# A change to a kernel

A Trainium2 kernel in raw Bass. Each change is traced through the code before it is run; then its result is given, and at the end why.

## The inputs

The reference program's inputs, by name, type and shape:

~~~text
L0_attn_x_bld: float32 [2, 1024, 128]
L0_attn_Wq: float32 [128, 16, 64]
L0_attn_Wkv_down: float32 [128, 32]
L0_attn_Wk_up: float32 [32, 16, 64]
L0_attn_Wv_up: float32 [32, 16, 64]
L0_attn_Wout: float32 [16, 64, 128]
L0_ffn_base_W: float32 [128, 128]
L0_ffn_base_b: float32 [128]
L0_ffn_shared_A: float32 [16, 128]
L0_ffn_shared_B: float32 [128, 16]
L0_ffn_routed_A: float32 [6, 16, 128]
L0_ffn_routed_B: float32 [6, 128, 16]
L0_ffn_router_W: float32 [6, 128]
L0_ffn_router_b: float32 [6]
L0_c: float32 [2, 128]
L0_wmod: float32 [128, 768]
L1_attn_in_proj_w: float32 [384, 128]
L1_attn_in_proj_b: float32 [384]
L1_attn_out_w: float32 [128, 128]
L1_attn_out_b: float32 [128]
L1_ffn_norm_w: float32 [128]
L1_ffn_w_macro: float32 [4, 128]
L1_ffn_w_micro: float32 [4, 2, 128]
L1_ffn_w1: float32 [8, 256, 128]
L1_ffn_w2: float32 [8, 128, 256]
L1_c: float32 [2, 128]
L1_wmod: float32 [128, 768]
~~~

## The kernel

This version passes the check below. Parts that the changes do not touch are left out, as marked.

~~~python
from contextlib import ExitStack
import numpy as np
import concourse.bass as bass
from concourse import mybir
F32 = mybir.dt.float32
F16 = mybir.dt.float16
BF16 = mybir.dt.bfloat16
ALU = mybir.AluOpType
ACT = mybir.ActivationFunctionType
AX = mybir.AxisListType
P = 128
B, L, D = 2, 1024, 128
T = B * L
NT = T // P
CH = 512
NC = T // CH
# ... lines 17 to 20 left out
NH, HD1, WIN, SHIFT = 8, 16, 64, 32
NGR, E1, F1 = 4, 8, 256
UP = 64.0
# ... lines 24 to 66 left out
UNITS = 2 * NC * E1
# ... lines 68 to 78 left out
def program(nc, a, out):
    with ExitStack() as ctx:
        def sb(name, shape, dt=F32):
            return ctx.enter_context(nc.sbuf_tensor(name, shape, dt))
        def sem(name):
            return ctx.enter_context(nc.semaphore(name))
        bank = [ctx.enter_context(nc.psum_tensor(f"bank{i}", [P, CH], F32)) for i in range(2)]
        stT = ctx.enter_context(nc.psum_tensor("stT", [P, 2, 2 * CH], F32))
        bankY = ctx.enter_context(nc.psum_tensor("bankY", [P, CH], F32))
        bankM = ctx.enter_context(nc.psum_tensor("bankM", [P, CH], F32))
# ... lines 89 to 107 left out
        NR = R0 * (E0 + 1)
# ... lines 109 to 119 left out
        head_of = sb("head_of", [P, NH])
        wv_eo = sb("wv_eo", [P, 2, NH // 2, 2 * HD1])
        bq_s = sb("bq_s", [P, 1])
        ga2 = sb("ga2", [P, B])
        ob_v = sb("ob_v", [P, 1])
# ... lines 125 to 131 stand in the diff
        wq_wo = sa("wq_wo", [P, H0, D])
        wk_wv = sa("wk_wv", [P, H0, C0])
        wqT, wo = wq_wo[0:HD0], wq_wo[HD0:P]
# ... lines 135 to 138 left out
        lat_hi = sa("lat_hi", [P, T], F16)
        lat = sa("lat", [97, T], F16)
        latO = sa("latO", [P, NT, C0])
        ones32 = sa("ones32", [P, C0])
        q_hi0 = sa("q_hi0", [P, NG // 2, L], F16)
        q_lo0 = sa("q_lo0", [P, NG // 2, L], F16)
        q_hi = [q_hi0[:], xc[:].bitcast(F16).rearrange("p (g t) -> p g t", t=L)]
        q_lo = [q_lo0[:], sq[:].bitcast(F16).rearrange("p (g t) -> p g t", t=L)]
        q_st = sa("q_st", [97, B * H0, L], F16)
# ... lines 148 to 153 left out
        neg_max = sa("neg_max", [GR * QB, P], F16)
# ... lines 155 to 166 left out
        wx = sb("wx", [P, NT, NR])
        wxT = sb("wxT", [NR, T])
        lowr = sb("lowr", [NR, 2, CH])
# ... lines 170 to 188 stand in the diff
            "c_loaded", "w_attn_loaded", "ident_step", "consts", "csil_step", "silu_ready", "mod_product",
            "gate_step", "x_turned", "xT_ready", "qk_product", "qk_ready", "vo_product", "vo_ready", "lat_product",
            "lat_hi", "lat_top", "lat_ready", "latO_product", "latO_ready", "q_product", "q_hi_ready", "q_lo_ready", "q_staged", "q_lo_later",
# ... lines 192 to 194 left out
        x_loaded = [sem(f"x_loaded{c}") for c in range(NC)]
        q_placed = [sem(f"q_placed{i}") for i in range(len(Q_LOTS))]
        N = {n: sem("n_" + n) for n in ("mean", "centred", "squared", "var", "ln", "rstd", "scaled", "h")}
        W = {n: sem("w_" + n) for n in (
            "small_loaded", "w12_loaded", "consts_b", "logits", "exp_in", "exp_out", "weights_ready",
            "wx_turned", "wxT_ready", "low_product", "low_ready", "ffn_product", "ffn_ready", "x_ffn",
            "prep", "bias_product", "k_product", "k_biased", "hwin_ready", "q_product", "v_product", "q_ready", "k_ready",
            "v_ready", "s_product", "max_ready",
            "sub_ready", "exp_ready", "p_turned", "pT_ready", "o_product", "inv_ready",
# ... lines 204 to 211 stand in the diff
        block = ctx.enter_context(nc.Block())
        def norm_count(k, name, v):
# ... lines 214 to 219 left out
        def need(eng, s, v):
            if not isinstance(v, int) or v > 0:
                eng.wait_ge(s, v)
        def windows(eng, body):
            def slot(j):
                body(j, lambda d: (j - d, (j - d) % 2) if 0 <= j - d < NT else None)
            for j in range(6):
                slot(j)
# ... lines 228 to 230 left out
            for j in range(NT, NT + LAST_STAGE):
                slot(j)
# ... lines 233 to 237 left out
        def need_low(eng, u):
            if u >= 0:
                eng.wait_ge(E["hid_lo_odd" if u % 2 else "hid_lo_even"], u // 2 + 1)
# ... lines 241 to 258 left out
        def _(sp):
            for c in range(NC):
                sp.dma_start(x_rows[:, 4 * c:4 * c + 4, :], x_dram[:, 4 * c:4 * c + 4, :]).then_inc(x_loaded[c], 16)
                if c == 0:
                    sp.dma_start(cT[:, 0, :], a["c0T"]).then_inc(S["c_loaded"], 16)
                    sp.dma_start(cT[:, 1, :], a["c1T"]).then_inc(S["c_loaded"], 16)
                if c == 1:
                    sp.dma_start(wmod[:, 0, :], a["wmod0"]).then_inc(S["c_loaded"], 16)
                    sp.dma_start(wmod[:, 1, :], a["wmod1"]).then_inc(S["c_loaded"], 16)
            sp.dma_start(wqT, a["wqT"]).then_inc(S["w_attn_loaded"], 16)
            sp.dma_start(wkT, a["wkT"]).then_inc(S["w_attn_loaded"], 16)
            sp.dma_start(wvT, a["wvT"]).then_inc(S["w_attn_loaded"], 16)
            sp.dma_start(wo, a["wo"]).then_inc(S["w_attn_loaded"], 16)
            for r in range(GR):
                sp.dma_start(wkv[:, r, :], a["wkv"]).then_inc(S["w_attn_loaded"], 16)
            for dst, name in ((bwT, "bwT"), (downT, "downT"), (up, "up"), (rw, "rw"), (bb, "bb"), (wqkv, "wqkv"),
                              (bqkv, "bqkv"), (owT, "owT"), (ob, "ob"), (nw, "nw"), (wrT, "wrT")):
                sp.dma_start(dst[:], a[name]).then_inc(W["small_loaded"], 16)
            sp.dma_start(rb[:], a["rb"].partition_broadcast(P)).then_inc(W["small_loaded"], 16)
            def place_queries(lot):
                g0, g1 = Q_LOTS[lot]
                sp.wait_ge(S["q_hi_ready"], 2 * g1)
                sp.wait_ge(*((S["q_lo_later"], 2 * g1 - 2) if lot else (S["q_lo_ready"], 2)))
                bq, g2, g3 = g0 // GR, g0 % GR, g0 % GR + g1 - g0
                for j in range(GR):
                    for row, src in ((0, q_hi), (C0, q_lo), (2 * C0, q_hi)):
                        sp.dma_start(q_st[row:row + C0, GR * g0 + j:GR * g1:GR, :],
                                     src[bq][C0 * j:C0 * j + C0, g2:g3, :]).then_inc(q_placed[lot], 16)
            place_queries(0)
            place_queries(1)
            for g in range(NG):
                sp.wait_ge(S["neg_max_ready"], g + 1)
                sp.dma_start(q_st[96:97, GR * g:GR * g + GR, :].rearrange("o j (i t) -> o (j i) t", t=P),
                             neg_max[:]).then_inc(S["max_placed"], 16)
# ... lines 293 to 300 stand in the diff
            sp.wait_ge(S["stored"], 16 * NC)
        @block.gpsimd
        def _(pool):
            pool.memset(identf[:], 0.0).then_inc(S["ident_step"], 1)
            pool.wait_ge(S["ident_step"], 1)
            pool.affine_select(out=identf[:], in_=identf[:], compare_op=ALU.not_equal, fill=1.0, base=0,
                               pattern=[[-1, P]], channel_multiplier=1).then_inc(S["ident_step"], 1)
# ... lines 308 to 313 left out
            pool.affine_select(out=identb[:], in_=identb[:], compare_op=ALU.not_equal, fill=1.0, base=0,
                               pattern=[[-1, P]], channel_multiplier=1).then_inc(S["consts"], 1)
            pool.affine_select(out=maskb[:], in_=maskb[:], compare_op=ALU.is_ge, fill=NEG, base=0,
                               pattern=[[-1, P]], channel_multiplier=1).then_inc(S["consts"], 1)
            pool.wait_ge(S["consts"], 4)
            pool.memset(lat[96:97, :], 1.0).then_inc(S["consts"], 1)
            pool.wait_ge(S["consts"], 5)
            pool.memset(ones32[:], 1.0).then_inc(S["consts"], 1)
# ... lines 322 to 344 stand in the diff
            wv = wqkv[:, 2 * D:3 * D].rearrange("p (n e k) -> p n e k", e=2, k=HD1)
            for e in range(2):
                pool.tensor_copy(wv_eo[:, e, :, e * HD1:(e + 1) * HD1], wv[:, :, e, :]).then_inc(W["pchain"], 1)
            def later_low(g, c):
                n, cs = 2 * g + c, slice(c * CH, (c + 1) * CH)
                pool.wait_ge(S["q_staged"], n - 1)
                pool.tensor_tensor(q_lo[g // GR][:, g % GR, cs], q_stage[n % 2], q_hi[g // GR][:, g % GR, cs],
                                   ALU.subtract).then_inc(S["q_lo_later"], 1)
            def normalise(g):
# ... lines 354 to 356 left out
                pool.tensor_tensor(y_n[:, g % 3, 1, :], y_raw[:, 1, :], ln_sum[:, 1, :], ALU.mult)\
                    .then_inc(S["y_n1_ready"], 1)
            def mask(t):
                for hs in (slice(0, 2), slice(2, 4)):
# ... lines 361 to 363 left out
                    pool.affine_select(out=tri, in_=tri, compare_op=ALU.is_ge, fill=0.0, base=0,
                                       pattern=[[0, 2], [1, P]], channel_multiplier=-1)\
# ... lines 366 to 377 left out
            for t in range(STEPS + 2):
# ... lines 379 to 383 left out
                if 0 <= pp < STEPS // 2:
                    add_pair(pp, slice(2 - 2 * (t % 2), 4 - 2 * (t % 2)))
# ... lines 386 to 392 stand in the diff
                if stage(2):
                    i, q = stage(2)
                    need(pool, W["v_product"], i - 1)
                    pool.sem_inc(S["pool_passed"], 1)
                    pool.tensor_copy(hwin[:, q, :], hT[:, bass.ds(i * P, P)]).then_inc(W["hwin_ready"], 1)
                if stage(0):
                    i, q = stage(0)
                    need(pool, W["s_product"], i - 1)
                    pool.sem_inc(S["pool_passed"], 1)
                    shape = [P, NH, WIN]
                    for w in range(2):
                        pool.tensor_tensor(kx[:, q, w],
                                           kT[:, bass.ds(i * P + w * WIN, WIN)].unsqueeze(1).broadcast_to(shape),
                                           head_of[:].unsqueeze(2).broadcast_to(shape), ALU.mult)\
                            .then_inc(W["k_ready"], 1)
            windows(pool, window)
            for u in range(1, UNITS, 2):
                pool.wait_ge(E["hid_hi"], u + 1)
                pool.tensor_tensor(hidh[:, u % HH, 1, :], hid[:, u % HB, :], hidh[:, u % HH, 0, :], ALU.subtract)\
                    .then_inc(E["hid_lo_odd"], 1)
        @block.tensor
        def _(pe):
            mm = pe.matmul
# ... lines 416 to 603 left out
            for i in range(NT):
                if i % 4 == 0:
                    pe.wait_ge(N["h"], norm_count(1, "h", i // 4 + 1))
                m = mm(bank[0][:, i * E0:(i + 1) * E0], hT[:, i * P:(i + 1) * P], rw[:], start=True, stop=True)
            m.then_inc(W["logits"], 1)
            lowb, outb = (bank[1], bankY), (bankM, bank[0])
            def low(c):
                if c >= 2:
                    pe.wait_ge(W["low_ready"], c - 1)
                mm(lowb[c % 2][0:NR, :], downT[:], hT[:, c * CH:(c + 1) * CH], start=True, stop=True)\
# ... lines 614 to 616 left out
            pe.wait_ge(W["weights_ready"], 1)
# ... lines 618 to 621 left out
            for c in range(NC):
                if c >= 2:
                    pe.wait_ge(W["ffn_ready"], c - 1)
                mm(outb[c % 2][:], bwT[:], hT[:, c * CH:(c + 1) * CH], start=True, stop=False)
                pe.wait_ge(W["low_ready"], c + 1)
                mm(outb[c % 2][:], up[:], lowr[:, c % 2, :], start=False, stop=True).then_inc(W["ffn_product"], 1)
# ... lines 628 to 634 stand in the diff
                pe.wait_ge(N["h"], norm_count(2, "h", (3, 3, h2_count, h2_count)[c]))
                need(pe, W["k_biased"], c - 1)
                mm((bankY, bankM)[c % 2][:], wqkv[:, D:2 * D], hT[:, c * CH:(c + 1) * CH], start=True, stop=True)\
                    .then_inc(W["k_product"], 1)
            def out_product(c):
# ... lines 640 to 642 left out
                mm(bank[c % 2][:], owT[:], oT[:, c * CH:(c + 1) * CH], start=True, stop=True)\
                    .then_inc(W["att_product"], 1)
            def window(j, stage):
                if stage(1):
# ... lines 647 to 649 left out
                    need(pe, W["sub_ready"], i - 1)
                    for w in range(2):
                        m = mm(quad[q][WIN * w:WIN * w + WIN, :], qw[:, q, WIN * w:WIN * w + WIN],
                               kx[:, q, w].rearrange("p h k -> p (h k)"), start=True, stop=True)
# ... lines 654 to 675 left out
                if stage(4):
# ... lines 677 to 681 left out
                    for w in range(2):
                        for r in range(NH // 2):
                            mm(o[32 * r:32 * r + 32, w * WIN:(w + 1) * WIN], vw[:, q, w, 32 * r:32 * r + 32],
                               pT[:, q, r * P + w * WIN:r * P + (w + 1) * WIN], start=True, stop=True)
                    for r in range(NH // 2):
                        m = mm(o[32 * r:32 * r + 32, P:2 * P], ones_eo[:], pT[:, q, r * P:(r + 1) * P],
# ... lines 688 to 697 left out
            def mean(c):
# ... lines 699 to 701 left out
                mm(quad[c % 2], mean_w[:], xT[:, c * CH:(c + 1) * CH], start=True, stop=True).then_inc(N["mean"], 1)
            def var(k, c):
                pe.wait_ge(N["squared"], norm_count(k, "squared", c + 1))
                if k < 5:
# ... lines 706 to 712 stand in the diff
                    to = bank[1][:]
# ... lines 714 to 720 stand in the diff
                m.then_inc(E["logits"], 1)
# ... lines 722 to 728 stand in the diff
            def turn_out(c):
                pe.wait_ge(x_final, c + 1)
                need(pe, S["out_rows"], c)
                for i in range(4):
                    m = pe.transpose(bankM[:, i * P:(i + 1) * P], xT[:, (4 * c + i) * P:(4 * c + i + 1) * P],
                                     identf[:])
                m.then_inc(S["out_turned"], 1)
            def first_product(u):
                q, e = u // E1, u % E1
                cs = slice(q % NC * CH, (q % NC + 1) * CH)
                if e == 0:
                    pe.wait_ge(E["xn_lo"], q + 1)
                need(pe, E["act"], u - 1)
                for f in range(2):
                    at = e * F1 + f * P
                    for t, (wp, xp) in enumerate(((0, 0), (0, 1), (1, 0))):
# ... lines 745 to 757 stand in the diff
                if e == 0:
                    need(pe, E["z"], q - 1)
                    if q in (3, 5):
                        pe.wait_ge(N["ln"], norm_count(5, "ln", q - 1))
                for n, (f, wp, hp) in enumerate([(f, *p) for f in range(2) for p in ((0, 0), (0, 1), (1, 0))]):
                    at = (2 * e + f) * P
                    m = mm(bank[q % 2][:], w2h[:, wp, at:at + P], hidh[:, u % HH, hp, f * CH:(f + 1) * CH],
                           start=(e == 0 and n == 0), stop=(e == E1 - 1 and n == 5))
# ... lines 766 to 774 left out
            logits(0, 0)
# ... lines 776 to 780 left out
            turn_weights(0, 1)
            pe.wait_ge(W["w_lo"], 2)
# ... lines 783 to 791 stand in the diff
                    var(5, 2 * h)
                    var(5, 2 * h + 1)
                if s == 4:
# ... lines 795 to 802 stand in the diff
                    turn_out(OUT_AT.index(u))
                second_product(u)
            turn_out(NC - 1)
        @block.scalar
        def _(act):
            A = nc.scalar.activation
            act.preload_act_table_set("natural_log_exp_and_others")
            act.wait_ge(S["c_loaded"], 64)
            A(csil[:, 0, :], cT[:].rearrange("p l b -> p (l b)"), ACT.Exp, scale=-1.0).then_inc(S["csil_step"], 1)
            for c in range(NC):
                act.wait_ge(S["x_turned"], c + 1)
                A(xT[:, c * CH:(c + 1) * CH], quad[c], ACT.Copy).then_inc(S["xT_ready"], 1)
            def norm(k, eps, centre):
                for i in range(NC + 1):
                    if i < NC:
                        cs = slice(i * CH, (i + 1) * CH)
                        act.wait_ge(N["centred"], norm_count(k, "centred", i + 1))
                        A(sq[:, cs], xc[:, cs], ACT.Square).then_inc(N["squared"], 1)
                    if i >= 1:
                        cs = slice((i - 1) * CH, i * CH)
                        act.wait_ge(N["var"], norm_count(k, "var", i))
                        A(rstd[:, cs], quad[2 + (i - 1) % 2], ACT.Ln, bias=epsc[:, eps:eps + 1]).then_inc(N["ln"], 1)
                        act.wait_ge(N["ln"], norm_count(k, "ln", i))
                        A(rstd[:, cs], rstd[:, cs], ACT.Exp, scale=-0.5).then_inc(N["rstd"], 1)
            norm(0, 0, True)
            act.wait_ge(S["qk_product"], 1)
            A(qk[:], bank[0][:], ACT.Copy, scale=HD0 ** -0.5).then_inc(S["qk_ready"], 1)
            def latents(c):
                act.wait_ge(S["lat_product"], c + 1)
                cs = slice(c * CH, (c + 1) * CH)
                A(lat_hi[:, cs], bank[c % 2][:], ACT.Copy).then_inc(S["lat_hi"], 1)
                A(lat[0:2 * C0, cs], bank[c % 2][0:2 * C0, :], ACT.Copy).then_inc(S["lat_top"], 1)
            def queries(g, c):
                n = 2 * g + c
                act.wait_ge(S["q_product"], n + 1)
                A(q_hi[g // GR][:, g % GR, c * CH:(c + 1) * CH], q_bank(n), ACT.Copy).then_inc(S["q_hi_ready"], 1)
                if n >= 2:
                    need(act, S["q_lo_later"], n - 3)
                    A(q_stage[n % 2], q_bank(n), ACT.Copy).then_inc(S["q_staged"], 1)
# ... lines 842 to 845 left out
            def exps(t, part):
# ... lines 847 to 853 left out
                for j in (2 * part, 2 * part + 1):
                    e = 4 * t + j
                    act.wait_ge(S["st_ready"], e + 1)
                    A(probs_of(t)[:, j, 0:width], bank[e % 2][:, 0:width], ACT.Exp).then_inc(S["exp_done"], 1)
            def move_y(g, c):
# ... lines 859 to 861 left out
                A(y_raw[:, c, :], bankY[:], ACT.Copy).then_inc(S["y_moved"], 1)
            def log_sum(g, c):
# ... lines 864 to 866 left out
                A(ln_sum[:, c, :], bankM[:], ACT.Ln).then_inc(S["ln_done"], 1)
            def inverse(g, c):
                act.wait_ge(S["ln_done"], 2 * g + c + 1)
                A(ln_sum[:, c, :], ln_sum[:, c, :], ACT.Exp, scale=-1.0).then_inc(S["inv_ready"], 1)
            def negate_max(g):
# ... lines 872 to 874 left out
                A(neg_max[:], quad[2][0:GR * QB, 0:P], ACT.Copy, scale=-1.0).then_inc(S["neg_max_ready"], 1)
# ... lines 876 to 896 left out
            norm(1, 0, True)
            act.wait_ge(W["exp_in"], 1)
# ... lines 899 to 905 stand in the diff
            outb = (bankM, bank[0])
            for c in range(NC):
# ... lines 908 to 910 left out
                A(ffn[:, c % 2, :], outb[c % 2][:], ACT.Identity, bias=bb[:]).then_inc(W["ffn_ready"], 1)
            norm(2, 0, True)
            act.wait_ge(W["prep"], 1)
            for c in range(NC):
                act.wait_ge(W["k_product"], c + 1)
                A(kT[:, c * CH:(c + 1) * CH], (bankY, bankM)[c % 2][:], ACT.Identity, bias=bqkv[:, 1:2])\
                    .then_inc(W["k_biased"], 1)
            def window(j, stage):
                if stage(2):
                    i, q = stage(2)
                    act.wait_ge(W["sub_ready"], i + 1)
                    need(act, W["p_turned"], i - 1)
                    A(pw[:, q], sub[:, q], ACT.Exp).then_inc(W["exp_ready"], 1)
# ... lines 924 to 929 left out
                if stage(3):
# ... lines 931 to 933 left out
                    A(pT[:, q], quad[2 + q][:], ACT.Copy).then_inc(W["pT_ready"], 1)
# ... lines 935 to 939 left out
            for c in range(NC):
# ... lines 941 to 943 left out
                A(ffn[:, c % 2, :], bank[c % 2][:], ACT.Identity, bias=ob_v[:]).then_inc(W["att_ready"], 1)
            def square(k, c):
# ... lines 946 to 951 left out
                cs = slice(c * CH, (c + 1) * CH)
                A(sq[:, cs], (xc if k == 3 else z)[:, cs], ACT.Square).then_inc(N["squared"], 1)
            def inv_root(k, c):
                cs = slice(c * CH, (c + 1) * CH)
                bank_v = quad[2 + c % 2] if k < 5 else (bankM, bank[1])[c % 2][:]
                act.wait_ge(N["var"], norm_count(k, "var", c + 1))
                A(rstd[:, cs], bank_v, ACT.Ln, bias=epsc[:, min(k, 4) - 3:min(k, 4) - 2]).then_inc(N["ln"], 1)
                act.wait_ge(N["ln"], norm_count(k, "ln", c + 1))
                A(rstd[:, cs], rstd[:, cs], ACT.Exp, scale=-0.5).then_inc(N["rstd"], 1)
            def xn_high(k, c):
                act.wait_ge(E["xn"], NC * k + c + 1)
                if k:
                    act.wait_ge(E["pre"], E1 * (c + 1))
                A(xnh[:, 0, c * CH:(c + 1) * CH], xc[:, c * CH:(c + 1) * CH], ACT.Copy).then_inc(E["xn_hi"], 1)
# ... lines 966 to 974 stand in the diff
                    .then_inc(S["out_rows"], 1)
            square(3, 0)
# ... lines 977 to 989 left out
            exp_logits(0, 0)
            square(4, 2)
# ... lines 992 to 1000 stand in the diff
                A(hid[:, u % HB, :], stT[:, u % 2, :], ACT.Silu, scale=1.0 / UP).then_inc(E["act"], 1)
            def hidden_high(u):
                act.wait_ge(E["hid_w"], u + 1)
                need(act, E["y"], u - HH + 1)
                A(hidh[:, u % HH, 0, :], hid[:, u % HB, :], ACT.Copy).then_inc(E["hid_hi"], 1)
            for u in range(UNITS + 2):
                k, h, s = next_half(u - AHEAD) if u < UNITS else (0, 0, -1)
# ... lines 1008 to 1015 left out
                    xn_high(k, 2 * h)
                    xn_high(k, 2 * h + 1)
# ... lines 1018 to 1024 stand in the diff
                    hidden_high(u - 2)
                if u < UNITS:
                    silu(u)
            rows_out(NC - 1)
        def add_ffn(dve, V, c):
            dve.wait_ge(W["ffn_ready"], c + 1)
            cs = slice(c * CH, (c + 1) * CH)
            V.scalar_tensor_tensor(out=xT[:, cs], in0=ffn[:, c % 2, :], scalar=mod[:, 0, 5, c // 2:c // 2 + 1],
                                   in1=xT[:, cs], op0=ALU.mult, op1=ALU.add).then_inc(W["x_ffn"], 1)
# ... lines 1034 to 1039 left out
        def _(dve):
# ... lines 1041 to 1052 left out
            def centre(k):
                for c in range(NC):
                    cs = slice(c * CH, (c + 1) * CH)
                    dve.wait_ge(N["mean"], norm_count(k, "mean", c + 1))
                    V.tensor_tensor(xc[:, cs], xT[:, cs], quad[c % 2], ALU.subtract).then_inc(N["centred"], 1)
# ... lines 1058 to 1069 left out
            def norm(k, l, sh, sc, shifted=False):
                if k:
                    centre(k)
                for c in range(NC):
# ... lines 1074 to 1076 left out
                    V.scalar_tensor_tensor(out=xc[:, cs], in0=xc[:, cs], scalar=mod[:, l, sc, b:b + 1],
                                           in1=rstd[:, cs], op0=ALU.mult, op1=ALU.mult).then_inc(N["scaled"], 1)
# ... lines 1079 to 1088 left out
            def queries(g, c):
# ... lines 1090 to 1092 left out
                V.tensor_tensor(q_lo[g // GR][:, g % GR, cs], q_bank(n), q_hi[g // GR][:, g % GR, cs],
                                ALU.subtract).then_inc(S["q_lo_ready"], 1)
# ... lines 1095 to 1099 left out
            V.tensor_copy(vo[:].rearrange("p g d -> p (g d)"), bankM[:]).then_inc(S["vo_ready"], 1)
            dve.wait_ge(S["latO_product"], 1)
            V.tensor_copy(latO[:], bankY[:].rearrange("p (n c) -> p n c", c=C0)).then_inc(S["latO_ready"], 1)
# ... lines 1103 to 1164 left out
            def top_two(x, w, tiny):
# ... lines 1166 to 1168 left out
                other = x.unsqueeze(2).broadcast_to([P, NT, n, n])
                own = x.unsqueeze(3).broadcast_to([P, NT, n, n])
                then(V.tensor_tensor(g, other, own, ALU.is_gt))
                then(V.tensor_tensor(q, other, own, ALU.is_equal))
                then(V.tensor_tensor(q, q, earlier[:, 0:n, 0:n].unsqueeze(1).broadcast_to([P, NT, n, n]), ALU.mult))
# ... lines 1174 to 1177 left out
                then(V.tensor_tensor(w, x, r, ALU.mult))
                s1 = st[:, 4, :, 0:1]
                then(V.tensor_reduce(s1, w.unsqueeze(2), AX.X, ALU.add))
                then(V.tensor_scalar(s1, s1, tiny, None, ALU.add))
                then(V.reciprocal(s1, s1))
                then(V.tensor_tensor(w, w, s1.broadcast_to([P, NT, n]), ALU.mult))
            norm(1, 0, 3, 4)
            dve.wait_ge(W["logits"], 1)
            l0 = lg[:, :, 0:E0]
            then(V.tensor_tensor(l0, bank[0][:, 0:NT * E0].rearrange("p (t e) -> p t e", e=E0),
                                 rb[:].unsqueeze(1).broadcast_to([P, NT, E0]), ALU.add))
# ... lines 1189 to 1195 stand in the diff
            V.tensor_copy(wx[:, :, R0:NR].rearrange("p t (e r) -> p t e r", r=R0),
                          wts[:, :, 0:E0].unsqueeze(3).broadcast_to([P, NT, E0, R0])).then_inc(W["weights_ready"], 1)
            lowb = (bank[1], bankY)
            for c in range(NC):
# ... lines 1200 to 1203 left out
                V.tensor_tensor(lowr[:, c % 2, :], lowb[c % 2][0:NR, :], wxT[:, c * CH:(c + 1) * CH], ALU.mult)\
# ... lines 1205 to 1208 left out
            then(V.tensor_scalar(bq_s[:], bqkv[:, 0:1], HD1 ** -0.5, None, ALU.mult))
            V.tensor_scalar(ga2[:], mod[:, 1, 2, :], 2.0, None, ALU.mult).then_inc(W["prep"], 1)
            norm(2, 1, 0, 1, shifted=True)
            dve.wait_ge(W["bias_product"], 1)
# ... lines 1213 to 1219 stand in the diff
                    i, q = stage(5)
                    dve.wait_ge(W["o_product"], i + 1)
                    o = (bankY, bankM)[q]
                    V.reciprocal(inv_w[:, q, :], o[:, P:2 * P]).then_inc(W["inv_ready"], 1)
                    dve.wait_ge(W["inv_ready"], i + 1)
                    V.tensor_tensor(oT[:, bass.ds(i * P, P)], o[:, 0:P], inv_w[:, q, :], ALU.mult)\
                        .then_inc(W["o_ready"], 1)
                if stage(1):
                    i, q = stage(1)
                    s4 = quad[q].rearrange("p (h k) -> p h k", h=NH)
# ... lines 1230 to 1232 left out
                    need(dve, W["exp_ready"], i - 1)
                    V.tensor_tensor(sub[:, q], s4, mx[:, q, :].unsqueeze(2).broadcast_to([P, NH, WIN]),
                                    ALU.subtract).then_inc(W["sub_ready"], 1)
            windows(dve, window)
            def add_attention(c):
                dve.wait_ge(W["att_ready"], c + 1)
                b = c // 2
                for to, at, m in shifted_pieces_back(c):
                    V.scalar_tensor_tensor(out=xT[:, to:to + m], in0=ffn[:, c % 2, at:at + m],
                                           scalar=ga2[:, b:b + 1], in1=xT[:, to:to + m], op0=ALU.mult,
                                           op1=ALU.add).then_inc(W["x_att"], 1)
            def centre_chunk(c):
                cs = slice(c * CH, (c + 1) * CH)
                dve.wait_ge(N["mean"], norm_count(3, "mean", c + 1))
                V.tensor_tensor(xc[:, cs], xT[:, cs], quad[c % 2], ALU.subtract).then_inc(N["centred"], 1)
            def modulate(c):
                cs, b = slice(c * CH, (c + 1) * CH), c // 2
                dve.wait_ge(N["rstd"], norm_count(3, "rstd", c + 1))
                V.scalar_tensor_tensor(out=xc[:, cs], in0=xc[:, cs], scalar=mod[:, 1, 4, b:b + 1],
                                       in1=rstd[:, cs], op0=ALU.mult, op1=ALU.mult).then_inc(N["scaled"], 1)
                dve.wait_ge(N["scaled"], norm_count(3, "scaled", c + 1))
                V.tensor_scalar(z[:, cs], xc[:, cs], mod[:, 1, 3, b:b + 1], None, ALU.add).then_inc(N["h"], 1)
            def rms(k, c):
                cs = slice(c * CH, (c + 1) * CH)
                dve.wait_ge(N["rstd"], norm_count(4 + k, "rstd", c + 1))
                V.scalar_tensor_tensor(out=xc[:, cs], in0=z[:, cs], scalar=nw[:], in1=rstd[:, cs],
                                       op0=ALU.mult, op1=ALU.mult).then_inc(E["xn"], 1)
            def xn_low(k, c):
# ... lines 1261 to 1273 stand in the diff
                    i.then_inc(W["dchain"], 1)
                dve.wait_ge(W["dchain"], chain2[0])
# ... lines 1276 to 1285 left out
            def route(k, h, step):
                if step == 0:
                    dve.wait_ge(E["logits"], 2 * k + h + 1)
                    both(V.tensor_copy(lgh, bankM[:, 0:HT * 12].rearrange("p (t e) -> p t e", e=12)))
                    lm, lu = lgh[:, :, 0:NGR], lgh[:, :, NGR:12].rearrange("p t (g e) -> p t g e", e=2)
                    both(V.tensor_reduce(stm, lm.unsqueeze(2), AX.X, ALU.max),
                         V.tensor_reduce(stu, lu, AX.X, ALU.max))
                    both(V.tensor_tensor(lm, lm, stm.broadcast_to([P, HT, NGR]), ALU.subtract))
                    V.tensor_tensor(lu, lu, stu.unsqueeze(3).broadcast_to([P, HT, NGR, 2]), ALU.subtract)\
                        .then_inc(E["exp_in"], 1)
                if step == 1:
                    dve.wait_ge(E["exp_out"], 2 * k + h + 1)
# ... lines 1298 to 1315 left out
                if step == 4:
# ... lines 1317 to 1320 left out
                    V.tensor_tensor(w4[:, :, :, 1], best, w4[:, :, :, 0], ALU.subtract)\
                        .then_inc(E["weights_ready"], 1)
            def add_mixed(q):
                cs = slice(q % NC * CH, (q % NC + 1) * CH)
                dve.wait_ge(E["y"], E1 * (q + 1))
                V.scalar_tensor_tensor(out=z[:, cs], in0=bank[q % 2][:], scalar=1.0 / UP, in1=z[:, cs],
                                       op0=ALU.mult, op1=ALU.add).then_inc(E["z"], 1)
            def final(c):
                cs = slice(c * CH, (c + 1) * CH)
                dve.wait_ge(E["z"], NC + c + 1)
                V.scalar_tensor_tensor(out=xT[:, cs], in0=z[:, cs], scalar=mod[:, 1, 5, c // 2:c // 2 + 1],
                                       in1=xT[:, cs], op0=ALU.mult, op1=ALU.add).then_inc(x_final, 1)
# ... lines 1333 to 1349 left out
            modulate(3)
            route(0, 0, 2)
            route(0, 0, 3)
# ... lines 1353 to 1365 stand in the diff
                V.tensor_tensor(hidh[:, u % HH, 1, :], hid[:, u % HB, :], hidh[:, u % HH, 0, :], ALU.subtract)\
                    .then_inc(E["hid_lo_even"], 1)
            weigh_hidden(0)
            weigh_hidden(1)
            for u in range(UNITS):
                k, h, s = next_half(u - 1)
                at = u - 1
                if at % E1 == 0 and at > 0:
                    add_mixed(at // E1 - 1)
# ... lines 1375 to 1377 left out
                if s == 7:
                    xn_low(k, 2 * h)
# ... lines 1380 to 1387 stand in the diff
                    hidden_low(u)
                if u + 2 < UNITS:
# ... lines 1390 to 1392 left out
def kernel(**inputs):
# ... lines 1394 to 1396 left out
    lay = {
        "x": v["L0_attn_x_bld"],
        "c0T": v["L0_c"].T, "c1T": v["L1_c"].T, "wmod0": v["L0_wmod"], "wmod1": v["L1_wmod"],
# ... lines 1400 to 1402 left out
        "bwT": v["L0_ffn_base_W"].T, "bb": v["L0_ffn_base_b"][:, None],
        "downT": np.concatenate([v["L0_ffn_shared_A"][None], v["L0_ffn_routed_A"]]).reshape(-1, D).T,
        "up": np.concatenate([v["L0_ffn_shared_B"][None], v["L0_ffn_routed_B"]]).transpose(0, 2, 1).reshape(-1, D),
        "rw": v["L0_ffn_router_W"].T, "rb": v["L0_ffn_router_b"],
        "wqkv": v["L1_attn_in_proj_w"].T, "bqkv": v["L1_attn_in_proj_b"].reshape(3, D).T,
# ... lines 1408 to 1423 left out
~~~

## The check

Each version is built for the chip and then run in the instruction-level simulator with its race detector on. The run must end, and the outputs must be finite and agree with the reference within bounds. A version can fail by a data race, a semaphore race, a deadlock, NaN or inf, wrong values, a read of memory that it has not written, or a refusal by the build. The simulator fills memory that was never written with NaN and refuses most reads of bytes that still belong to an earlier tile.

## Change 1, to the kernel above

~~~diff
--- before.py
+++ after.py
@@ -125,7 +125,6 @@
         ones_eo = sb("ones_eo", [P, 2 * HD1])
         nw = sb("nw", [P, 1])
         wrT = sb("wrT", [P, NGR + E1])
-        spread = sb("spread", [104, E1, P], F16)
         attn = ExitStack()
         def sa(name, shape, dt=F32):
             return attn.enter_context(nc.sbuf_tensor(name, shape, dt))
@@ -170,19 +169,21 @@
         ffn = sb("ffn", [P, 2, CH])
         hwin = sb("hwin", [P, 2, P])
         qw = sb("qw", [P, 2, P])
-        kx = sb("kx", [P, 2, 2, NH, WIN])
+        cb1 = sb("cb1", [P, E1, CH])
+        kx = cb1[:, 0:4, :].rearrange("p (q w) (h k) -> p q w h k", q=2, h=NH)
         vw = sb("vw", [P, 2, 2, P])
         mx = sb("mx", [P, 2, NH])
-        sub = sb("sub", [P, 2, NH, WIN])
-        pw = sb("pw", [P, 2, NH, WIN])
+        sub = cb1[:, 4:6, :].rearrange("p q (h k) -> p q h k", h=NH)
+        pw = cb1[:, 6:8, :].rearrange("p q (h k) -> p q h k", h=NH)
         pT = sb("pT", [P, 2, NH // 2 * P])
         inv_w = sb("inv_w", [P, 2, P])
-        w1 = sb("w1", [P, E1 * F1])
-        w2 = sb("w2", [P, E1 * F1])
+        w12 = sb("w12", [P, 2, E1 * F1])
+        w1, w2 = w12[:, 0, :], w12[:, 1, :]
         w1h = sb("w1h", [P, 2, E1 * F1], F16)
         w2h = sb("w2h", [P, 2, E1 * F1], F16)
         xnh = sb("xnh", [P, 2, T], F16)
-        cT16 = sb("cT16", [104, T], F16)
+        cT32 = wxT[0:E1, :]
+        cbw = [w12[:].rearrange("p n (a t) -> p (n a) t", t=CH), cb1[:]]
         hid = sb("hid", [P, HB, 2 * CH])
         hidh = sb("hidh", [P, HH, 2, 2 * CH], F16)
         S = {n: sem(n) for n in (
@@ -204,8 +205,9 @@
             "o_ready", "att_product", "att_ready", "x_att",
             "w_hi", "w_lo", "dchain", "pchain")}
         E = {n: sem("e_" + n) for n in (
-            "xn", "xn_hi", "xn_lo", "logits", "exp_in", "exp_out", "weights_ready", "cw_turned", "c_hi", "c_lo", "pre", "act",
-            "hid_w", "hid_hi", "hid_lo_even", "hid_lo_odd", "y", "cb", "z")}
+            "xn", "xn_hi", "xn_lo", "logits", "exp_in", "exp_out", "weights_ready", "cw_turned", "cw_moved",
+            "pre", "act", "hid_w", "hid_hi", "hid_lo_even", "hid_lo_odd", "y", "z")}
+        cw_spread = [[sem(f"e_cw_spread{slot}_{e}") for e in range(E1)] for slot in range(2)]
         x_final = sem("x_final")
         x_dram = a["x"].rearrange("b (n p) d -> p (b n) d", p=P)
         out_dram = out.rearrange("b (n p) d -> p (b n) d", p=P)
@@ -293,8 +295,16 @@
                 if g < 2:
                     place_queries(2 + g)
             sp.wait_ge(S["x_updated"], NG)
-            sp.dma_start(w1[:], a["w1"]).then_inc(W["w12_loaded"], 16)
-            sp.dma_start(w2[:], a["w2"]).then_inc(W["w12_loaded"], 16)
+            sp.dma_start(w1, a["w1"]).then_inc(W["w12_loaded"], 16)
+            sp.dma_start(w2, a["w2"]).then_inc(W["w12_loaded"], 16)
+            for q in range(2 * NC):
+                c = q % NC
+                sp.wait_ge(E["cw_moved"], q + 1)
+                if q >= 2:
+                    sp.wait_ge(E["hid_w"], E1 * (q - 1))
+                for e in range(E1):
+                    sp.dma_start(cbw[q % 2][:, e, :], cT32[e:e + 1, c * CH:(c + 1) * CH].unsqueeze(1).broadcast_to([1, P, CH]))\
+                        .then_inc(cw_spread[q % 2][e], 16)
             for c in range(NC):
                 sp.wait_ge(S["out_rows"], c + 1)
                 sp.dma_start(out_dram[:, 4 * c:4 * c + 4, :], x_rows[:, 4 * c:4 * c + 4, :]).then_inc(S["stored"], 16)
@@ -322,23 +332,18 @@
             pool.memset(part_max[:], -3e38).then_inc(S["consts"], 1)
             pool.memset(earlier[:], 1.0).then_inc(W["pchain"], 1)
             pool.memset(head_of[:], 1.0).then_inc(W["pchain"], 1)
-            pool.memset(spread[:], 0.0).then_inc(W["pchain"], 1)
             pool.memset(wv_eo[:], 0.0).then_inc(W["pchain"], 1)
             pool.memset(ones_eo[:], 1.0).then_inc(W["pchain"], 1)
-            pool.wait_ge(W["pchain"], 5)
+            pool.wait_ge(W["pchain"], 4)
             pool.affine_select(out=earlier[:], in_=earlier[:], compare_op=ALU.is_ge, fill=0.0, base=-1,
                                pattern=[[1, E0], [-1, E0]], channel_multiplier=0).then_inc(W["pchain"], 1)
             pool.affine_select(out=head_of[:], in_=head_of[:], compare_op=ALU.is_ge, fill=0.0, base=0,
                                pattern=[[-HD1, NH]], channel_multiplier=1).then_inc(W["pchain"], 1)
-            pool.affine_select(out=spread[:], in_=spread[:], compare_op=ALU.not_equal, fill=1.0, base=0,
-                               pattern=[[-1, E1], [0, P]], channel_multiplier=1).then_inc(W["pchain"], 1)
             pool.affine_select(out=ones_eo[:], in_=ones_eo[:], compare_op=ALU.is_ge, fill=0.0, base=0,
                                pattern=[[-WIN, 2], [0, HD1]], channel_multiplier=1).then_inc(W["pchain"], 1)
-            pool.wait_ge(W["pchain"], 9)
+            pool.wait_ge(W["pchain"], 7)
             pool.affine_select(out=head_of[:], in_=head_of[:], compare_op=ALU.is_ge, fill=0.0, base=HD1 - 1,
                                pattern=[[HD1, NH]], channel_multiplier=-1).then_inc(W["pchain"], 1)
-            pool.affine_select(out=spread[:], in_=spread[:], compare_op=ALU.not_equal, fill=1.0, base=-96,
-                               pattern=[[-1, E1], [0, P]], channel_multiplier=1).then_inc(W["pchain"], 1)
             pool.affine_select(out=ones_eo[:], in_=ones_eo[:], compare_op=ALU.is_ge, fill=0.0, base=WIN - 1,
                                pattern=[[WIN, 2], [0, HD1]], channel_multiplier=-1).then_inc(W["pchain"], 1)
             pool.wait_ge(W["small_loaded"], 16 * 12)
@@ -386,7 +391,6 @@
             normalise(NG - 1)
             pool.wait_ge(S["x_updated"], NG)
             pool.memset(wx[:, :, 0:R0], 1.0).then_inc(W["consts_b"], 1)
-            pool.memset(cT16[0:96, :], 0.0).then_inc(W["consts_b"], 1)
             pool.wait_ge(N["h"], norm_count(2, "h", h2_count))
             pool.wait_ge(W["k_biased"], NC)
             def window(j, stage):
@@ -628,7 +632,7 @@
                 if c + 2 < NC:
                     low(c + 2)
             norm(2, lambda e, c: e.wait_ge(W["x_ffn"], c + 1), True)
-            pe.wait_ge(W["pchain"], 14)
+            pe.wait_ge(W["pchain"], 11)
             mm(bank[0][:, 2 * P:2 * P + 1], owT[:], bqkv[:, 2:3], start=True, stop=True)\
                 .then_inc(W["bias_product"], 1)
             for c in range(NC):
@@ -706,7 +710,7 @@
                     pe.wait_ge(N["ln"], norm_count(k, "ln", c + 1) - 2)
                     to = quad[2 + c % 2]
                 elif c % 2 == 0:
-                    pe.wait_ge(E["c_lo"], NC + c)
+                    pe.wait_ge(E["cw_moved"], NC + c)
                     to = bankM[:]
                 else:
                     pe.wait_ge(E["z"], c + 1)
@@ -714,7 +718,7 @@
                 mm(to, mean_w[:], sq[:, c * CH:(c + 1) * CH], start=True, stop=True).then_inc(N["var"], 1)
             def logits(k, h):
                 pe.wait_ge(E["xn"], NC * k + 2 * h + 2)
-                need(pe, E["c_lo"], NC * k + 2 * h)
+                need(pe, E["cw_moved"], NC * k + 2 * h)
                 for i in range(NT // 2):
                     at = (NT // 2 * h + i) * P
                     m = mm(bankM[:, i * 12:(i + 1) * 12], xc[:, at:at + P], wrT[:], start=True, stop=True)
@@ -722,7 +726,7 @@
             def turn_weights(k, c):
                 pe.wait_ge(E["weights_ready"], 2 * k + c // 2 + 1)
                 if c % 2:
-                    pe.wait_ge(E["c_lo"], NC * k + c)
+                    pe.wait_ge(E["cw_moved"], NC * k + c)
                 for i in range(4):
                     m = pe.transpose(bankM[0:E1, i * P:(i + 1) * P], wts[:, 4 * (c % 2) + i, :], identf[:])
                 m.then_inc(E["cw_turned"], 1)
@@ -745,13 +749,6 @@
                         m = mm(stT[:, u % 2, f * CH:(f + 1) * CH], w1h[:, wp, at:at + P],
                                xnh[:, xp, cs], start=(t == 0), stop=(t == 2))
                 m.then_inc(E["pre"], 1)
-            def spread_weights(u):
-                q, e = u // E1, u % E1
-                cs = slice(q % NC * CH, (q % NC + 1) * CH)
-                if e == 0:
-                    pe.wait_ge(E["c_lo"], q + 1)
-                need(pe, E["hid_w"], u)
-                mm(bankY[:], spread[:, e, :], cT16[:, cs], start=True, stop=True).then_inc(E["cb"], 1)
             def second_product(u):
                 q, e = u // E1, u % E1
                 need_low(pe, u)
@@ -783,9 +780,7 @@
             pe.wait_ge(N["ln"], norm_count(4, "ln", NC))
             first_product(0)
             first_product(1)
-            spread_weights(0)
             first_product(2)
-            spread_weights(1)
             for u in range(UNITS):
                 k, h, s = next_half(u)
                 if s == 1 and k == 1:
@@ -795,8 +790,6 @@
                     logits(k, h)
                 if u + AHEAD < UNITS:
                     first_product(u + AHEAD)
-                if u + 2 < UNITS:
-                    spread_weights(u + 2)
                 if s in (11, 14):
                     turn_weights(k, 2 * h + s // 14)
                 if u in OUT_AT:
@@ -899,7 +892,7 @@
             A(pr[:, :, 0:E0], lg[:, :, 0:E0], ACT.Exp).then_inc(W["exp_out"], 1)
             act.wait_ge(W["w12_loaded"], 32)
             for dst, src in ((w1h, w1), (w2h, w2)):
-                A(dst[:, 0, :], src[:], ACT.Copy, scale=UP).then_inc(W["w_hi"], 1)
+                A(dst[:, 0, :], src, ACT.Copy, scale=UP).then_inc(W["w_hi"], 1)
             for c in range(NC):
                 act.wait_ge(W["wx_turned"], c + 1)
                 A(wxT[:, c * CH:(c + 1) * CH], quad[c][0:NR, :], ACT.Copy).then_inc(W["wxT_ready"], 1)
@@ -966,9 +959,11 @@
             def exp_logits(k, h):
                 act.wait_ge(E["exp_in"], 2 * k + h + 1)
                 A(pr[:, 0:NT // 2], lg[:, 0:NT // 2], ACT.Exp).then_inc(E["exp_out"], 1)
-            def weights_high(k, c):
+            def move_weights(k, c):
                 act.wait_ge(E["cw_turned"], NC * k + c + 1)
-                A(cT16[0:E1, c * CH:(c + 1) * CH], bankM[0:E1, :], ACT.Copy).then_inc(E["c_hi"], 1)
+                if k:
+                    act.wait_ge(E["hid_w"], E1 * (c + 1))
+                A(cT32[:, c * CH:(c + 1) * CH], bankM[0:E1, :], ACT.Copy).then_inc(E["cw_moved"], 1)
             def rows_out(c):
                 act.wait_ge(S["out_turned"], c + 1)
                 A(x_rows[:, 4 * c:4 * c + 4, :].rearrange("p n d -> p (n d)"), bankM[:], ACT.Copy)\
@@ -992,9 +987,8 @@
             square(4, 3)
             inv_root(4, 2)
             inv_root(4, 3)
-            act.wait_ge(W["consts_b"], 2)
-            weights_high(0, 0)
-            weights_high(0, 1)
+            move_weights(0, 0)
+            move_weights(0, 1)
             def silu(u):
                 act.wait_ge(E["pre"], u + 1)
                 need_low(act, u - HB)
@@ -1018,7 +1012,7 @@
                 if s == 6:
                     exp_logits(k, h)
                 if s in (11, 14):
-                    weights_high(k, 2 * h + s // 14)
+                    move_weights(k, 2 * h + s // 14)
                 if u - AHEAD - 1 in OUT_AT:
                     rows_out(OUT_AT.index(u - AHEAD - 1))
                 if u >= 2:
@@ -1189,7 +1183,7 @@
             softmax_in(l0.unsqueeze(2), 0)
             V.tensor_copy(st[:, 5, :, 0:1], st[:, 0, :, 0:1]).then_inc(W["exp_in"], 1)
             dve.wait_ge(W["exp_out"], 1)
-            dve.wait_ge(W["pchain"], 14)
+            dve.wait_ge(W["pchain"], 11)
             softmax_out(pr[:, :, 0:E0].unsqueeze(2), 1)
             top_two(pr[:, :, 0:E0], wts[:, :, 0:E0], 1e-6)
             dve.wait_ge(W["consts_b"], 1)
@@ -1213,7 +1207,7 @@
             V.tensor_tensor(ob_v[:], bank[0][:, 2 * P:2 * P + 1], ob[:], ALU.add).then_inc(W["prep"], 1)
             for n, (dst, src) in enumerate(((w1h, w1), (w2h, w2))):
                 dve.wait_ge(W["w_hi"], n + 1)
-                V.scalar_tensor_tensor(out=dst[:, 1, :], in0=src[:], scalar=UP, in1=dst[:, 0, :],
+                V.scalar_tensor_tensor(out=dst[:, 1, :], in0=src, scalar=UP, in1=dst[:, 0, :],
                                        op0=ALU.mult, op1=ALU.subtract).then_inc(W["w_lo"], 1)
             def window(j, stage):
                 if stage(5):
@@ -1261,13 +1255,6 @@
                 cs = slice(c * CH, (c + 1) * CH)
                 dve.wait_ge(E["xn_hi"], NC * k + c + 1)
                 V.tensor_tensor(xnh[:, 1, cs], xc[:, cs], xnh[:, 0, cs], ALU.subtract).then_inc(E["xn_lo"], 1)
-            def weights_low(k, c):
-                cs = slice(c * CH, (c + 1) * CH)
-                dve.wait_ge(E["c_hi"], NC * k + c + 1)
-                if k == 0 and c == 0:
-                    dve.wait_ge(W["consts_b"], 2)
-                V.tensor_tensor(cT16[96:104, cs], bankM[0:E1, :], cT16[0:E1, cs], ALU.subtract)\
-                    .then_inc(E["c_lo"], 1)
             def both(*ins):
                 chain2[0] += len(ins)
                 for i in ins:
@@ -1353,13 +1340,11 @@
             rms(0, 2)
             route(0, 0, 4)
             rms(0, 3)
-            weights_low(0, 0)
-            weights_low(0, 1)
             def weigh_hidden(u):
                 dve.wait_ge(E["act"], u + 1)
-                dve.wait_ge(E["cb"], u + 1)
+                dve.wait_ge(cw_spread[u // E1 % 2][u % E1], 16 * (u // (2 * E1) + 1))
                 h2 = hid[:, u % HB, :].rearrange("p (f t) -> p f t", f=2)
-                V.tensor_tensor(h2, bankY[:].unsqueeze(1).broadcast_to([P, 2, CH]), h2, ALU.mult)\
+                V.tensor_tensor(h2, cbw[u // E1 % 2][:, u % E1, :].unsqueeze(1).broadcast_to([P, 2, CH]), h2, ALU.mult)\
                     .then_inc(E["hid_w"], 1)
             def hidden_low(u):
                 dve.wait_ge(E["hid_hi"], u + 1)
@@ -1380,8 +1365,6 @@
                     xn_low(k, 2 * h + 1)
                 if s in ROUTE_AT:
                     route(k, h, ROUTE_AT.index(s))
-                if s in (12, 15):
-                    weights_low(k, 2 * h + s // 15)
                 if u in OUT_AT:
                     final(OUT_AT.index(u))
                 if u % 2 == 0:
~~~

### Trace

1. The hunks, in order.
- `spread` goes.
- `kx`, `sub`, `pw` become views of `cb1`; `w1`, `w2` become views of `w12`; `cT16` goes; `cT32 = wxT[0:E1, :]`; `cbw` views `w12` and `cb1`.
- E loses `c_hi`, `c_lo`, `cb` and gains `cw_moved`; 16 semaphores `cw_spread`.
- SP gets a loop of 8x8 broadcast DMAs before the stores.
- Pool loses the spread and `cT16` work; `pchain` counts 5/9/14 become 4/7/11.
- PE waits on `cw_moved` in `var`, `logits` and `turn_weights`; `spread_weights` goes.
- ACT: `weights_high` becomes `move_weights`.
- DVE: `weights_low` goes; `weigh_hidden` reads `cbw`.

2. Does any `pchain` wait now miss? Memsets: earlier, head_of, wv_eo, ones_eo = 4. First selects: 3, total 7. Second selects: 2, total 9. `wv_eo` copies: 2, total 11. The waits 4, 7 and 11 match. `consts_b` now reaches 1, and the only wait left printed is for 1.

3. Shapes. `cb1` has 8x512 fp32 = 16384 bytes. `kx` used 2*2*8*64*4 = 8192, `sub` 4096, `pw` 4096: the same sum. `(q w)` = 4 and `(h k)` = 512 = 8*64 fit. `w12` "p n (a t)" gives a = 4, so 8 rows of 512. Space shrinks by 2048 (`spread`) and 4096 (`cT16`). Semaphores grow by 16 - 2 = 14 net; the printed name lists suggest a total under the 256 on the core, of which some are reserved, with part of S left out.

4. The DMA operand. Destination `cbw[q % 2][:, e, :]` is [128, 512]; source is `cT32[e:e+1, ...]`, [1, 128, 512] with step 0 in the middle. Is the differing rank accepted? The passing code sends `neg_max[:]`, rank 2, to a rank-3 view with a leading 1, so the builder takes such a pair. The source's partition comes from dim 0 and its middle dim does not step partitions. The Trainium skill's DMA rules say that a source may repeat, only a destination may not. Both slowest dims other than 1 are 128.

5. Who writes `cT32` before its first read? `A(cT32[:, c * CH:(c + 1) * CH], bankM[0:E1, :], ACT.Copy)` increments `cw_moved`, and SP waits `q + 1`. ACT writes in the order c = 0..3 for k = 0, then k = 1, so count q+1 covers chunk q. The last DVE reads of `wxT` feed `low_ready`, long before `weights_ready` in E.

6. Overwrite of `cT32` in the second round: `act.wait_ge(E["hid_w"], E1 * (c + 1))`. For c = 0 this is 8: `weigh_hidden(0..7)` done, each after its `cw_spread[0][e] >= 16`, so all eight reads of chunk 0 have landed. For c = 3 it is 32, units 24..31, slot 1 at 32. Closed.

7. Overwrite of `cbw`. q = 0 overwrites `w1`/`w2`: ACT reads them under `w_hi`, DVE under `w_lo`; DVE's later `weights_ready` leads through PE `cw_turned` and ACT to `cw_moved`. DVE is a strict FIFO by the Trainium skill's tensor engine page, and the attention chains lie between. q = 1 overwrites `kx`, `sub`, `pw`: their PE and ACT readers come before the same PE and ACT instructions in that chain, with attention finished and waited on. q = 2 waits `hid_w >= 8`, q = 3 waits 16, q = 7 waits 48: each covers the last reader of that slot.

8. Wait values in `weigh_hidden`: u = 0 gives slot 0, 16; u = 8 slot 1, 16; u = 16 slot 0, 16*2 = 32; u = 24 slot 1, 32; u = 63 slot 1, q = 7, 16*4 = 64. Slot 1 gets q = 1, 3, 5, 7, so 64 is the full count. Can two DMAs in flight share a semaphore? The second on one `(slot, e)` is issued only after `hid_w` shows the first was consumed, so no partial counts mix.

9. Could `wts` be overwritten before PE turned it, now that DVE waits on no `c_hi`? `route` starts with `E["logits"] >= 2k + h + 1`, and PE `logits(k, h)` waits `cw_moved >= NC*k + 2h`. For (0,1) that is 2, after `turn_weights(0, 1)`; for (1,1) it is 6. The order survives.

10. `bankM` now has one reader of the turned weights, ACT. `turn_weights` for odd c waits `cw_moved >= NC*k + c`; `logits` waits for both chunks; `var(5, 0)` waits 4, `var(5, 2)` waits 6. What about `turn_out(0)`, which waits `x_final` from DVE, where DVE formerly ran `weights_low(1, 3)`? `next_half` and `OUT_AT` are in lines left out. The structure suggests 16 units a half, with AHEAD = 3 from the three leading `first_product` calls; the last move then falls in ACT iteration 49. If `turn_out(0)` is at u >= 48, the preceding `first_product(51)` waits `act >= 50`, i.e. `silu(49)`, which follows that move in ACT's FIFO. An earlier place, just after the turn at 46, cannot be excluded from the printed lines, but nothing printed shows it.

11. Deadlock. Under that mapping `weigh_hidden(16)` runs in DVE iteration 14 and needs SP q = 2: `hid_w >= 8` and `cw_moved >= 3`. ACT moves chunk 2 in iteration 14 after `silu(13)` and `hidden_high(11)` (`hid_w` 12, already given by DVE). It needs `cw_turned` 3 from PE iteration 11, whose `first_product(14)` needs `act` 13. No cycle. Unit 32: the move is in ACT iteration 30, needs PE iteration 27 and `hid_w` 8; DVE then waits at iteration 30 with units to 31 needing `silu(31)`, after the move. PE `var(5, 0)` at 17 waits `cw_moved` 4, ACT iteration 17, needing `pre` 17 and the turn at 14. Free as well.

12. SP issues stores after q = 7. Nothing waits on `stored` except SP itself, so late stores block no engine. Removing `need(pe, E["hid_w"], u)` frees only `bankY`, which now has no later user.

13. Operands: `cbw` in `tensor_tensor` is SBUF fp32 starting at partition 0, as is `hid`; the middle broadcast matches [P, 2, 512]. ACT copies 8 PSUM partitions from 0 to SBUF partition 0. The values are now plain fp32 weights instead of a hi/lo pair sum, so accuracy is not lost.

14. Weighing: the riskiest new access is the broadcast DMA into reused `w12`/`cb1`, closed by `sp.wait_ge(E["hid_w"], E1 * (q - 1))` and the `cw_moved` chain. The remaining doubt is the `bankM` order at `turn_out(0)`, dependent on an unprinted constant. A pass is the likely result.

Verdict before the run: it passes the check (chance of passing: 84 in 100).

### Result

The version passed the check. It also gave the right result on a Trainium2 chip.

## Why change 1 passed

A near version failed with a semaphore race:

~~~text
SemaphoreRace: DVE (I-7628) waits for semaphore $213 e_cw_spread >= 16, which can be met by SP (I-156) (incremented it to 16) and also by SP (I-165) (incremented it to 144): on hardware the wait may pass after either.
~~~

From that version to this one:

~~~diff
--- before.py
+++ after.py
@@ -206,6 +206,7 @@
             "w_hi", "w_lo", "dchain", "pchain")}
         E = {n: sem("e_" + n) for n in (
-            "xn", "xn_hi", "xn_lo", "logits", "exp_in", "exp_out", "weights_ready", "cw_turned", "cw_moved", "cw_spread",
+            "xn", "xn_hi", "xn_lo", "logits", "exp_in", "exp_out", "weights_ready", "cw_turned", "cw_moved",
             "pre", "act", "hid_w", "hid_hi", "hid_lo_even", "hid_lo_odd", "y", "z")}
+        cw_spread = [[sem(f"e_cw_spread{slot}_{e}") for e in range(E1)] for slot in range(2)]
         x_final = sem("x_final")
         x_dram = a["x"].rearrange("b (n p) d -> p (b n) d", p=P)
@@ -304,5 +305,5 @@
                 for e in range(E1):
                     sp.dma_start(cbw[q % 2][:, e, :], cT32[e:e + 1, c * CH:(c + 1) * CH].unsqueeze(1).broadcast_to([1, P, CH]))\
-                        .then_inc(E["cw_spread"], 16)
+                        .then_inc(cw_spread[q % 2][e], 16)
             for c in range(NC):
                 sp.wait_ge(S["out_rows"], c + 1)
@@ -962,5 +963,5 @@
                 act.wait_ge(E["cw_turned"], NC * k + c + 1)
                 if k:
-                    act.wait_ge(E["cw_spread"], 16 * E1 * (c + 1))
+                    act.wait_ge(E["hid_w"], E1 * (c + 1))
                 A(cT32[:, c * CH:(c + 1) * CH], bankM[0:E1, :], ACT.Copy).then_inc(E["cw_moved"], 1)
             def rows_out(c):
@@ -1342,5 +1343,5 @@
             def weigh_hidden(u):
                 dve.wait_ge(E["act"], u + 1)
-                dve.wait_ge(E["cw_spread"], 16 * (u + 1))
+                dve.wait_ge(cw_spread[u // E1 % 2][u % E1], 16 * (u // (2 * E1) + 1))
                 h2 = hid[:, u % HB, :].rearrange("p (f t) -> p f t", f=2)
                 V.tensor_tensor(h2, cbw[u // E1 % 2][:, u % E1, :].unsqueeze(1).broadcast_to([P, 2, CH]), h2, ALU.mult)\
~~~

The easiest place to break is the counting of 64 row broadcasts. SP's `sp.wait_ge(E["cw_moved"], q + 1)` lets the eight copies of q = 1 start while those of q = 0 are still in flight, so up to sixteen DMAs run at once.

The near version counted all of them on one semaphore. Its message says that `e_cw_spread >= 16` can be met by I-156, reaching 16, and by I-165, reaching 144. As 144 is 9 * 16, I-165 is likely the ninth copy, q = 1, e = 0. The rule is on the Trainium skill's DMA page: DMAs in flight that share a semaphore can fill each other's counts, so each in-flight slot needs its own.

Here the copy does `.then_inc(cw_spread[q % 2][e], 16)`, and unit u waits for `16 * (u // (2 * E1) + 1)` on its own slot and expert. Each semaphore gets four copies, 16 to 64. The next copy on it comes two q later, behind `sp.wait_ge(E["hid_w"], E1 * (q - 1))`, which shows that the previous copy was waited for and its data read. The same wait protects the reused `cbw` bytes.

`move_weights` likewise changed from a `cw_spread` total to `act.wait_ge(E["hid_w"], E1 * (c + 1))`, which implies that the eight reads of that `cT32` chunk have landed.

The trace in hindsight. Step 8 decided it: separate semaphores, and a second copy on each only after `hid_w` proves the first consumed. Steps 6 and 7 closed the overwrites of `cT32` and `cbw`. A recount gives the same values: 16, 32 and 64 for the waits, 8 to 48 for `hid_w`, 4/7/11 for `pchain`, and 14 more semaphores.



Step 10 rested on left-out lines (`next_half`, `OUT_AT`), and step 11 used the same mapping. Step 4 inferred the builder's acceptance of the operand ranks from a like DMA. The simulator pass settles the ranks, and shows no deadlock or race over `bankM` in the checked program; the chip run gave the right result, without proving every timing.

To carry over. When one semaphore is to count DMAs that SP issues in batches, check whether a later batch can start before the earlier one is waited for and before its increments have all arrived. If it can, and a wait counts only part of what is in flight, each in-flight slot needs its own semaphore, and the next DMA on it must be ordered after the wait for the previous one or after that one's increments.
